# A change to a kernel

A Trainium2 kernel in raw Bass for eight cores. Each change is traced through the code before it is run; then its result is given, and at the end why.

## The inputs

From the reference program:

~~~python
kernel_name = 'mk_sandwich_d1_jaxref_1024_27425e'
def setup_inputs(seed: int = 0):
    np.random.seed(seed)
    _w = jnp.asarray
    def _L0_attn_setup():
        import jax, jax.numpy as jnp
        import numpy as np
        NUM_HEADS = 16
        WINDOW = 256
        def _sliding_window_attn(x, wq, wk, wv, wo):
            B, S, D = x.shape
            H, W = (NUM_HEADS, WINDOW)
            Dh = D // H
            nb = S // W
            def proj(w):
                y = (x @ w.T).reshape(B, nb, W, H, Dh)
                return y.transpose(0, 3, 1, 2, 4)
            q = proj(wq)
            k = proj(wk)
            v = proj(wv)
            zpad = jnp.zeros((B, H, 1, W, Dh), dtype=x.dtype)
            kpad = jnp.concatenate([zpad, k], axis=2)
            vpad = jnp.concatenate([zpad, v], axis=2)
            k2 = jnp.concatenate([kpad[:, :, :-1], kpad[:, :, 1:]], axis=3)
            v2 = jnp.concatenate([vpad[:, :, :-1], vpad[:, :, 1:]], axis=3)
            scores = jnp.einsum('bhjqd,bhjkd->bhjqk', q, k2) / jnp.sqrt(jnp.asarray(Dh, dtype=x.dtype))
            qi = jnp.arange(W)[:, None]
            ki = jnp.arange(2 * W)[None, :]
            band = (ki >= qi + 1) & (ki <= qi + W)
            kpos_ok = (jnp.arange(nb)[:, None, None] - 1) * W + ki[None] >= 0
            mask = band[None] & kpos_ok
            neg = jnp.finfo(scores.dtype).min
            scores = jnp.where(mask[None, None], scores, neg)
            attn = jax.nn.softmax(scores, axis=-1)
            out = jnp.einsum('bhjqk,bhjkd->bhjqd', attn, v2)
            out = out.transpose(0, 2, 3, 1, 4).reshape(B, S, D)
            return out @ wo.T
        key = jax.random.key(seed)
        k1, k2, k3, k4, k5 = jax.random.split(key, 5)
        B, S, D = (2, 4096, 1024)
        scale = 0.02
        return {'x': jax.random.normal(k1, (B, S, D), dtype=jnp.float32), 'wq': jax.random.normal(k2, (D, D), dtype=jnp.float32) * scale, 'wk': jax.random.normal(k3, (D, D), dtype=jnp.float32) * scale, 'wv': jax.random.normal(k4, (D, D), dtype=jnp.float32) * scale, 'wo': jax.random.normal(k5, (D, D), dtype=jnp.float32) * scale}
    _L0_attn_in = _L0_attn_setup()
    def _L0_ffn_setup():
        import jax, jax.numpy as jnp
        import numpy as np
        INPUT_SIZE = 1024
        OUTPUT_SIZE = 1024
        key = jax.random.key(seed)
        kx, kt, kp, ktn, kpn = jax.random.split(key, 5)
        x = jax.random.normal(kx, (8, 2048, INPUT_SIZE), dtype=jnp.float32)
        theta = jax.random.normal(kt, (INPUT_SIZE, OUTPUT_SIZE), dtype=jnp.float32) * 0.02
        phi = jax.random.normal(kp, (INPUT_SIZE, OUTPUT_SIZE), dtype=jnp.float32) * 0.02
        theta_noise = jax.random.normal(ktn, (INPUT_SIZE, OUTPUT_SIZE), dtype=jnp.float32) * 0.01
        phi_noise = jax.random.normal(kpn, (INPUT_SIZE, OUTPUT_SIZE), dtype=jnp.float32) * 0.01
        return {'x': x, 'theta': theta, 'phi': phi, 'theta_noise': theta_noise, 'phi_noise': phi_noise}
    _L0_ffn_in = _L0_ffn_setup()
    _d = {
        "L0_attn_x": _L0_attn_in["x"],
        "L0_attn_wq": _L0_attn_in["wq"],
        "L0_attn_wk": _L0_attn_in["wk"],
        "L0_attn_wv": _L0_attn_in["wv"],
        "L0_attn_wo": _L0_attn_in["wo"],
        "L0_ffn_theta": _L0_ffn_in["theta"],
        "L0_ffn_phi": _L0_ffn_in["phi"],
        "L0_ffn_theta_noise": _L0_ffn_in["theta_noise"],
        "L0_ffn_phi_noise": _L0_ffn_in["phi_noise"],
    }
    _x0 = _d["L0_attn_x"]
    _d["L0_attn_x"] = jax.random.normal(jax.random.fold_in(jax.random.key(seed), 1), (16, 2048, 1024), dtype=_x0.dtype)
    del _x0
    return _d
~~~

## The kernel

This version passes the check below. Parts that the changes do not touch are left out, as marked.

~~~python
import contextlib
import numpy as np
import ml_dtypes
import concourse.bass as bass
import concourse.mybir as mybir
from concourse.bass_utils import run_bass_kernel_spmd
F32 = mybir.dt.float32
BF16 = mybir.dt.bfloat16
AF = mybir.ActivationFunctionType
ALU = mybir.AluOpType
AX = mybir.AxisListType
D = 1024
DH = 64
W = 256
KC = 8
# ... lines 16 to 23 left out
class Prog:
# ... lines 25 to 28 left out
    def wait(self, *toks):
        for tok in toks:
            if tok is None:
                continue
            ctr, val = tok
            if self.seen.get(ctr, 0) < val:
                self.seen[ctr] = val
                self.ops.append((None, ctr.sem, val))
    def do(self, fn):
        self.ops.append((fn, None, 0))
    def inc(self, fn):
        self.ctr.v += 1
        self.ops.append((fn, self.ctr.sem, 1))
        return (self.ctr, self.ctr.v)
# ... lines 43 to 46 left out
    def turn(self, ctr, out, in_):
# ... lines 48 to 50 left out
    def emit(self, eng):
        for fn, sem, n in self.ops:
            if fn is None:
                eng.wait_ge(sem, n)
            elif sem is None:
# ... lines 56 to 58 left out
def build_nc(seqs=2, nblk=8):
    NB = seqs * nblk
# ... lines 61 to 64 left out
    w_d = [nc.dram_tensor(n, [D, D], F32, kind="ExternalInput").ap()
           for n in ["wkT", "wqT", "wvT", "woT"]]
    tr_d = [[nc.dram_tensor(n, [D, D], F32, kind="ExternalInput").ap() for n in p]
# ... lines 68 to 72 left out
    trig_d = nc.dram_tensor("trig", [2, 2, 128, KC * D], BF16).ap()
    sums_d = nc.dram_tensor("sums", [2, 2, 128, 8192], BF16).ap()
    with contextlib.ExitStack() as ctx:
        E = ctx.enter_context
        wreg = [E(nc.sbuf_tensor(f"wreg{i}", [128, 16384], BF16)) for i in range(4)]
        x_sb = E(nc.sbuf_tensor("x_sb", [128, 2048], F32))
        xth = E(nc.sbuf_tensor("xth", [128, 2048], BF16))
        xtl = E(nc.sbuf_tensor("xtl", [128, 2048], BF16))
        q_sb = E(nc.sbuf_tensor("q_sb", [128, 2048], F32))
        k_sb = E(nc.sbuf_tensor("k_sb", [128, 4096], F32))
        v_sb = E(nc.sbuf_tensor("v_sb", [128, 4096], F32))
        p_sb = E(nc.sbuf_tensor("p_sb", [128, 1536], F32))
        pt_sb = E(nc.sbuf_tensor("pt_sb", [128, 1536], F32))
        aoh = E(nc.sbuf_tensor("aoh", [128, 2048], BF16))
        aol = E(nc.sbuf_tensor("aol", [128, 2048], BF16))
        o_sb = E(nc.sbuf_tensor("o_sb", [128, 1024], F32))
        r_sb = E(nc.sbuf_tensor("r_sb", [128, 2048], F32))
        xnh = E(nc.sbuf_tensor("xnh", [128, 2048], BF16))
        mask = E(nc.sbuf_tensor("mask_s", [128, 256], F32))
        eye = E(nc.sbuf_tensor("eye_s", [128, 128], F32))
# ... lines 93 to 99 stand in the diff
        c_const = new("d_const")
        c_x = [new(f"d_x{i}") for i in range(2)]
        c_xt = [new(f"d_xt{i}") for i in range(2)]
        c_w = [new(f"d_w{i}") for i in range(6)]
# ... lines 104 to 107 left out
        c_ts = new("d_ts")
        c_cs = [new(f"d_cs{i}") for i in range(2)]
        c_res = [new(f"d_res{i}") for i in range(2)]
        c_y = [new(f"d_y{i}") for i in range(2)]
# ... lines 112 to 127 stand in the diff
                r0 = blk * W + tt * 128
                tok["x", tt] = sp.dma(c_x[tt], x_sb[:, tt * 1024:(tt + 1) * 1024], src[r0:r0 + 128, :])
        load_x(x_d, 0)
        sp.dma(c_const, cst[:], cst_d)
        sp.dma(c_const, eye[:], eye_d)
        t_const = sp.dma(c_const, mask[:], mask_d)
        ac.wait(t_const)
        ac.inc(lambda e: e.activation(stats[:, 220:221], eye[:, 0:1], AF.Copy))
        def ln_stats(src, base, i, waits):
            dv.wait(*waits)
# ... lines 138 to 142 left out
        def ln_rstd(base, n, t):
# ... lines 144 to 152 left out
            po.wait(t, t_const)
# ... lines 154 to 161 left out
        def ln_x(split=True):
# ... lines 163 to 170 left out
            def high(i):
                hi = xnh[:, i * 1024:(i + 1) * 1024]
                ac.wait(*tok["xn", i], tok.get("xt_done"))
                tok["xn", i] = (ac.inc(lambda e: e.activation(hi, halves[i], AF.Copy)),)
            def low(i):
                hi = xnh[:, i * 1024:(i + 1) * 1024]
                lo = x_sb[:].bitcast(BF16)[:, i * 2048:i * 2048 + 1024]
                th = tok["xn", i][0]
                dv.wait(th)
                tl = dv.inc(lambda e: e.scalar_tensor_tensor(
                    lo, halves[i], 1.0, hi, op0=ALU.mult, op1=ALU.subtract))
                tok["xn", i] = (th, tl)
            parts = [lambda: stat(0), lambda: stat(1), rstd, lambda: app(0), lambda: app(1)]
# ... lines 184 to 188 left out
        def xt_fill(f, waits):
            dsth, dstl = xts[0]
            b = TB[f % 2]
            pe.wait(*tok["xn", 0], *tok["xn", 1], t_const, *bfree[b])
            t = None
            for i in range(4):
                kc, tt = 2 * f + i // 2, i % 2
                t = pe.inc(lambda e, i=i, kc=kc, tt=tt, b=b: e.transpose(
                    bank[b][:, i * 128:(i + 1) * 128],
                    x_sb[:, tt * 1024 + kc * 128:tt * 1024 + (kc + 1) * 128], eye[:]))
            dh = dsth[:, f * 512:(f + 1) * 512]
            dl = dstl[:, f * 512:(f + 1) * 512]
            ac.wait(t, *waits)
            th = ac.inc(lambda e, b=b: e.activation(dh, bank[b][:], AF.Copy))
            dv.wait(th, *waits)
            tl = dv.inc(lambda e, b=b: e.scalar_tensor_tensor(
                dl, bank[b][:], 1.0, dh, op0=ALU.mult, op1=ALU.subtract))
            bfree[b] = (tl,)
            tok["xt", 0, f] = (th, tl)
            tok["xt_pe"] = t
# ... lines 209 to 216 left out
        def xt_first():
            dsth, dstl = xts[0]
            done = [None] * 4
# ... lines 220 to 226 left out
            for f in range(4):
                dh, dl = dsth[:, f * 512:(f + 1) * 512], dstl[:, f * 512:(f + 1) * 512]
                ac.wait(done[f])
                th = ac.inc(lambda e, f=f, dh=dh: e.activation(dh, bank[4 + f][:], AF.Copy))
                dv.wait(th)
                tl = dv.inc(lambda e, f=f, dh=dh, dl=dl: e.scalar_tensor_tensor(
# ... lines 233 to 236 left out
        def xt_rows(par, waits):
            xlo = x_sb[:].bitcast(BF16)
            sp.wait(*waits, *tok["xn", 0], *tok["xn", 1])
            for tt in range(2):
                for dst, src in zip(xts[par], (xnh[:, tt * 1024:(tt + 1) * 1024],
                                               xlo[:, tt * 2048:tt * 2048 + 1024])):
                    out = dst.rearrange("p (k t) -> p k t", t=256)[:, :, tt * 128:(tt + 1) * 128]
                    t = sp.turn(c_xt[par], out, src)
            for f in range(4):
                tok["xt", par, f] = (t,)
            tok["xt_done"] = t
# ... lines 248 to 276 stand in the diff
                dst = k_sb[:, o:o + 256]
                sc = 1.0
# ... lines 279 to 347 stand in the diff
                t = ln_stats(o_sb[:], LN_O, 0, [te])
                st["t"] = ln_rstd(LN_O, 1, t)
            def app():
                tn = ln_apply(o_sb[:], o_sb[:], LN_O, 0, st["t"])
                r = r_sb[:, tt * 1024:(tt + 1) * 1024]
                po.wait(tn, tok["r"])
                ta = po.inc(lambda e: e.tensor_tensor(r, r, o_sb[:], ALU.add))
                tok["o_free"] = ta
                r0 = g * W + tt * 128
                sp.wait(ta)
                tok["x2"] = sp.dma(c_x2, x2_d[r0:r0 + 128, :], r)
            return [stat, app]
        def tiles(g, qs):
            return (range(2 - qs, 3) if g % nblk == 0 else range(3))
        def unit(e, qs):
            return (2 * e + qs) * 384
        def scores(g, hp, qs):
# ... lines 365 to 372 stand in the diff
            if not j0 and g % 2 == 1:
                pieces.append((0, 384, 0, qs * 128))
            else:
                if not j0:
                    pieces.append((0, k0, (g - 1) % 2, qs * 128))
                pieces.append((max(k0, c0), 384, g % 2, max(k0, c0) - k0))
            t = None
            for n, (a, b, buf, tk) in enumerate(pieces):
                for e2 in range(2):
                    lq = q_sb[64 * e2:64 * e2 + 64, hp * 256 + qs * 128:hp * 256 + qs * 128 + 128]
# ... lines 383 to 391 left out
            for e2 in range(2):
                pu = p_sb[:, unit(e2, qs) + c0:unit(e2, qs) + c1]
                sc = bank[sbk[e2]][:, c0:c1]
# ... lines 395 to 403 left out
                ac.wait(tm, tok.get(("t", qs)))
# ... lines 405 to 410 left out
            po.wait(texp, tr)
# ... lines 412 to 415 left out
        def transposes(g, hp, qs):
            ps = tiles(g, qs)
            c0 = ps[0] * 128
            for e2 in range(2):
                u = unit(e2, qs)
                b = TB[e2]
                pe.wait(tok["p", e2, qs], *bfree[b])
                t = None
                for p in ps:
                    t = pe.inc(lambda e, p=p, u=u, b=b: e.transpose(
                        bank[b][:, p * 128:(p + 1) * 128], p_sb[:, u + p * 128:u + (p + 1) * 128], eye[:]))
                tok["t", qs] = t
                dst, src = pt_sb[:, u + c0:u + 384], bank[b][:, c0:384]
                if e2 == 0:
                    ac.wait(t, tok.get("av_last"))
                    te = ac.inc(lambda e, dst=dst, src=src: e.activation(dst, src, AF.Copy))
                else:
                    dv.wait(t, tok.get("av_last"))
                    te = dv.inc(lambda e, dst=dst, src=src: e.tensor_copy(dst, src))
                bfree[b] = (te,)
                tok["pt", e2, qs] = te
        def attend(g, hp):
            j0 = g % nblk == 0
            b, h0 = AB, (hp % 2) * 256
            pe.wait(*(tok["pt", e2, qs] for e2 in range(2) for qs in range(2)))
            pe.wait(tok["v", g, hp // 4], *bfree[b])
            pv, cv = ((g - 1) % 2) * 2048, (g % 2) * 2048
            t = None
            both = (0, 256)
            plan = [(cv, 256, 768, both), (cv + 1024, 640, 768, (128, 256))]
            if not j0:
                plan = [(pv + 1024, 128, 640, both), plan[0], (pv, 0, 128, (0, 128)), plan[1]]
            for n, (vo, a, z, (q0, q1)) in enumerate(plan):
                for e2 in range(2):
                    lv = v_sb[:, vo + (2 * hp + e2) * DH:vo + (2 * hp + e2 + 1) * DH]
                    base = e2 * 768
                    if q1 - q0 == 256:
                        rp = pt_sb[:, base + a:base + z].rearrange("p (a b) -> p a b", b=256)[:, :, 0:128]
                        out = bank[b][64 * e2:64 * e2 + 64, h0:h0 + 256].rearrange("p (a b) -> p a b", b=128)
                    else:
                        rp = pt_sb[:, base + a:base + z]
                        out = bank[b][64 * e2:64 * e2 + 64, h0 + q0:h0 + q1]
                    t = pe.inc(lambda e, lv=lv, rp=rp, out=out, s=(n == 0), z2=(n == len(plan) - 1):
                               e.matmul(out, lv, rp, start=s, stop=z2))
            tok["av", g, hp] = t
            tok["av_last"] = t
            if hp == 0:
                return None
            if hp == 1:
                return lambda: attend_out(g, aoh[:, 0:512], aol[:, 0:512], bank[b][:])
            cols = slice(hp * 256, (hp + 1) * 256)
            return lambda: attend_out(g, aoh[:, cols], aol[:, cols], bank[b][:, h0:h0 + 256])
        def attend_out(g, dh, dl, av):
            t = tok["av_last"]
            ac.wait(t, tok.get(("o_pe", g - 1)))
            th = ac.inc(lambda e: e.activation(dh, av, AF.Copy))
            dv.wait(t, th, tok.get(("o_pe", g - 1)))
            tl = dv.inc(lambda e: e.scalar_tensor_tensor(
                dl, av, 1.0, dh, op0=ALU.mult, op1=ALU.subtract))
            bfree[AB] = (th, tl)
            tok["ao", g] = (th, tl)
        def weight_load(which, c, stage, ctr, waits=()):
            src = w_d[which][c * 256:(c + 1) * 256, :].rearrange("(a p) d -> p a d", p=128)
            sp.wait(*waits)
            tok["wl", which, c] = sp.dma(ctr, stage.rearrange("p (a d) -> p a d", d=D), src)
        def tile_load(which, kc, stage, ctr):
            src = w_d[which][kc * 128:(kc + 1) * 128, :]
            tok["wl", which, kc // 2] = tok["wlt", kc] = sp.dma(ctr, stage, src)
        def tile_hi(which, kc, stage, waits=()):
            dh = wreg[which][:, kc * 1024:(kc + 1) * 1024]
            ac.wait(*waits)
            th = ac.inc(lambda e: e.activation(dh, stage, AF.Copy))
            tok["wh", which, kc // 2] = tok["wth", which, kc] = th
        def tile_lo(which, kc, stage):
            dh = wreg[which][:, kc * 1024:(kc + 1) * 1024]
            dl = wreg[which][:, 8192 + kc * 1024:8192 + (kc + 1) * 1024]
            th = tok["wth", which, kc]
            dv.wait(th)
            tl = dv.inc(lambda e: e.scalar_tensor_tensor(
                dl, stage, 1.0, dh, op0=ALU.mult, op1=ALU.subtract))
            tok["wt2", which, kc] = tok["wc", which, kc // 2] = tok["w", which] = (th, tl)
        def weight_hi(which, c, stage, waits=()):
            dh = wreg[which][:, c * 2048:(c + 1) * 2048]
            ac.wait(tok["wl", which, c], *waits)
            tok["wh", which, c] = ac.inc(lambda e: e.activation(dh, stage, AF.Copy))
        def weight_lo(which, c, stage, waits=()):
            dh = wreg[which][:, c * 2048:(c + 1) * 2048]
            dl = wreg[which][:, 8192 + c * 2048:8192 + (c + 1) * 2048]
            th = tok["wh", which, c]
            dv.wait(tok["wl", which, c], th, *waits)
            tl = dv.inc(lambda e: e.scalar_tensor_tensor(
                dl, stage, 1.0, dh, op0=ALU.mult, op1=ALU.subtract))
            tok["wc", which, c] = tok["w", which] = (th, tl)
        def weight_pair(which, c, stage, waits=()):
            weight_hi(which, c, stage, waits)
            weight_lo(which, c, stage, waits)
        def first_kq(which):
            t = [None] * 8
            for kc in range(KC):
                th, tl = tok.get(("wt2", which, kc), tok["wc", which, kc // 2])
                xh = xth[:, kc * 256:(kc + 1) * 256]
                xl = xtl[:, kc * 256:(kc + 1) * 256]
                for lows in range(2):
                    pe.wait(*((tl,) if lows else (th, *tok["xt", 0, kc // 2])))
                    for m in range(8):
                        if kc == 0 and lows == 0:
                            pe.wait(*bfree[m])
                        terms = three(wh(which, kc, m * 128, 128), wl(which, kc, m * 128, 128), xh, xl)
                        for i in ((2,) if lows else (0, 1)):
                            a, r = terms[i]
                            f = lambda e, m=m, a=a, r=r, s=(kc == 0 and i == 0), z=(kc == 7 and i == 2): \
                                e.matmul(bank[m][:, 0:256], a, r, start=s, stop=z)
                            if kc == 7 and i == 2:
                                t[m] = pe.inc(f)
# ... lines 530 to 536 stand in the diff
            a, b = r_sb[:, 0:1024], r_sb[:, 1024:2048]
            return [lambda: trig_load(which, kc, c0, a, b), lambda: None, lambda: None,
                    lambda: trig_sum(which, a, b), lambda: trig_sin(which, a, b),
# ... lines 540 to 543 left out
        def trig_load(which, kc, c0, a, b):
            sp.wait(tok.get("x2"), tok.get("trig_free"), tok.get("wo_stage"))
            for n, dst in enumerate((a, b)):
                for i in range(2):
                    r0 = (kc + 4 * i) * 128
                    src = tr_d[which][n][r0:r0 + 128, :].rearrange("p (j c) -> p j c", j=2)[:, :, c0:c0 + 256]
# ... lines 550 to 558 left out
        def trig_sin(which, a, b):
            ac.wait(tok["trig_sum"], t_const)
# ... lines 561 to 565 left out
        def quarter_sums(a, b, n):
            q = lambda v, i, w=1: v[:, i * 256:(i + w) * 256]
            dv.wait(tok["trig_sin"], tok.get("quarters"))
# ... lines 569 to 578 left out
        def trig_high(v):
            ac.wait(tok["trig_sin"], tok.get("quarters"), tok.get("o_free"), tok.get("trig_st"))
            tok["trig_hi"] = ac.inc(lambda e: e.activation(obf[:, 0:1024], v, AF.Copy))
        def trig_low(v):
            th = tok["trig_hi"]
            dv.wait(th)
            tok["trig_lo"] = dv.inc(lambda e: e.scalar_tensor_tensor(
                obf[:, 1024:2048], v, 1.0, obf[:, 0:1024], op0=ALU.mult, op1=ALU.subtract))
        def trig_store(which, kc, c0):
            sp.wait(tok["trig_hi"], tok["trig_lo"])
            for n in range(2):
                for i in range(2):
                    o = (kc + 4 * i) * D
                    dst = trig_d[which, n, :, o:o + D].rearrange("p (j c) -> p j c", j=2)[:, :, c0:c0 + 256]
                    src = obf[:, n * 1024 + i * 512:n * 1024 + (i + 1) * 512].rearrange("p (j c) -> p j c", j=2)
                    tok["trig_st"] = sp.dma(c_ts, dst, src)
            tok["o_free"] = tok["trig_st"]
        def sums_store(which, kc, c0):
            tok["trig_free"] = tok["trig_lo"]
            sp.wait(tok["trig_hi"], tok["trig_lo"])
            for n in range(2):
                dst = sums_d[which, n].rearrange("p (q k) -> p q k", q=4)[:, :, kc * 512 + c0:kc * 512 + c0 + 256]
                src = obf[:, n * 1024:(n + 1) * 1024].rearrange("p (q c) -> p q c", q=4)
                tok["trig_st"] = sp.dma(c_ts, dst, src)
            tok["o_free"] = tok["trig_st"]
        def load_res(g):
            sp.wait(tok.get("x2"), tok.get("trig_free"), tok.get("wo_stage"))
# ... lines 606 to 610 left out
        sq, mg = f32v[:, 4096:6144], f32v[:, 6144:8192]
        def load_trig(waits):
            sp.wait(*waits)
            for r in range(2):
                for n in range(2):
                    tok["wt", r] = sp.dma(c_cs[r], wreg[r][:, n * 8192:(n + 1) * 8192], trig_d[r, n])
        def load_resid2(b):
            sp.wait(tok.get(("y", b % 2)))
            for tt in range(2):
                r0 = b * W + tt * 128
# ... lines 621 to 662 stand in the diff
                dv.wait(te)
                t = dv.inc(lambda e: e.tensor_add(m, m, sqh))
                ac.wait(t)
                st["t"] = ac.inc(lambda e: e.activation(m, m, AF.Sqrt))
            def stat():
                dv.wait(st["t"])
                o = LN_M[tt] + nh * 6
                st["t"] = dv.inc(lambda e: e.bn_stats(stats[:, o:o + 6], m))
                if fin:
                    st["t"] = ln_rstd(LN_M[tt], 1, st["t"])
            def app():
                row = tt * 1024
                dst = res[b % 2][:, row:row + 1024]
                both = mg[:, row:row + 1024]
                r0 = b * W + tt * 128
                for h in (1, 0):
                    mh, rh = both[:, h * 512:(h + 1) * 512], dst[:, h * 512:(h + 1) * 512]
                    tn = ln_apply(mh, mh, LN_M[tt], 0, st["t"])
                    q = (dv, po)[h]
                    q.wait(tn, tok["res", b % 2])
                    ta = q.inc(lambda e, rh=rh, mh=mh: e.tensor_tensor(rh, rh, mh, ALU.add))
                    tok["mg", tt, h] = ta
                for h in (0, 1):
                    sp.wait(tok["mg", tt, h])
                    tok["y", b % 2] = sp.dma(c_y[b % 2], y_d[r0:r0 + 128, h * 512:(h + 1) * 512],
                                             dst[:, h * 512:(h + 1) * 512])
            return [root, stat, app] if fin else [root, stat]
# ... lines 690 to 702 left out
        def load_sums(r, waits):
            sp.wait(*waits)
            for n in range(2):
                tok["ws", r] = sp.dma(c_ws[r], sums[r][n], sums_d[r, n])
        def rows_parts(b):
# ... lines 708 to 719 left out
            def diff(out, i0, i1, op, *waits):
                dv.wait(*waits)
# ... lines 722 to 728 left out
            def high(key, dst, src, *waits):
                ac.wait(*waits)
                st["h", key] = ac.inc(lambda e: e.activation(dst, src, AF.Copy))
            def low(key, dst, src, hi, *waits):
                dv.wait(st["h", key], *waits)
# ... lines 734 to 776 left out
        def wino(b):
            par = b % 2
            bk, st = {}, {}
            def product(r, name, xp, wp):
                first = (r, name) not in bk
                if first:
                    bk[r, name] = dense_bank()
                    pe.wait(*bfree[bk[r, name]])
# ... lines 785 to 787 left out
                pe.wait(tok["wx", par, kind, p], tok["wt", r])
# ... lines 789 to 806 left out
            def keep(r, name, n, t):
                ac.wait(t, tok.get(("hold", n)))
# ... lines 809 to 815 left out
            def square(r, tt, nh, src, t):
                dst = part(r, tt, nh)
                ac.wait(t, tok.get(("mg", tt, nh)))
# ... lines 819 to 822 left out
            def total(r, name, n, tt, nh, t):
                dst, src = part(r, tt, nh), bank[bk[r, name]]
                dv.wait(t, st["keep", n], tok.get(("mg", tt, nh)))
# ... lines 826 to 862 left out
        def run(steps, n):
            for _ in range(min(n, len(steps))):
                steps.pop(0)()
# ... lines 866 to 869 left out
        for kc, ctr in ((0, c_w[0]), (1, c_w[5])):
# ... lines 871 to 877 left out
        for kc in range(2):
# ... lines 879 to 888 left out
        if NB > 1:
            for f in ln_x(False):
                f()
        st_o = [(r_sb[:], c_w[4]), (v_sb[:, 2048:4096], c_w[5])]
        for c in range(2):
            weight_load(3, c, *st_o[c])
        for c in range(4):
# ... lines 896 to 913 stand in the diff
            return ([lambda: wo_tile(k0, False)]
                    + [lambda k=k: (wo_tile(k, True), wo_tile(k + 1, False)) for k in range(k0, k0 + 3)]
                    + [lambda: wo_tile(k0 + 3, True)])
        later += [lambda: None] * 5 + wo_parts(0)
        later += [lambda c=c: weight_load(3, c, *st_o[c % 2], tok["wc", 3, c - 2]) for c in (2, 3)]
        later += [lambda: None] * 4 + wo_parts(4)
        pend, done = [], 5
# ... lines 921 to 982 stand in the diff
                    elif g + 2 == NB:
                        load_x(x2_d, 0, [*gone, tok["x2"]])
                    elif NB > 1:
                        load_x(x2_d, 1, [*gone, tok["x2"]])
                if s == 2 and g > 0:
                    chunks = range((g - 1) * 16 // (NB - 2), min(g * 16 // (NB - 2), 16))
                    for i in chunks:
                        later += trig_chunk(i)
                    done = 5 if len(chunks) < 2 else 6
# ... lines 992 to 995 left out
                if s == (2 if last else done) and NB > 1:
                    later += ln_x()
                if s == 7 and g == NB - 2:
                    load_trig([tok["trig_st"], tok["kq", 0, g + 1, 7], tok["kq", 1, g + 1, 7]])
                if s == 1 and last:
                    sp.wait(tok["v", g, 1])
                    load_resid2(0)
                if s == 6 and last:
                    while later:
                        later.pop(0)()
# ... lines 1006 to 1014 stand in the diff
        load_sums(0, [tok["o_pe", NB - 1]])
# ... lines 1016 to 1032 stand in the diff
            for n, f in enumerate(wino(b)):
                f()
                if later:
                    later.pop(0)()
                if n > 0:
                    run(rows, 1)
        while later:
            later.pop(0)()
        sp.wait(tok["y", 0], tok.get(("y", 1)))
# ... lines 1042 to 1103 left out
~~~

## The check

Each version is built for the chip and then run in the instruction-level simulator with its race detector on. The run must end, and the outputs must be finite and agree with the reference within bounds. A version can fail by a data race, a semaphore race, a deadlock, NaN or inf, wrong values, a read of memory that it has not written, or a refusal by the build. The simulator fills memory that was never written with NaN and refuses most reads of bytes that still belong to an earlier tile.

## Change 1, to the kernel above

~~~diff
--- before.py
+++ after.py
@@ -93,7 +93,7 @@
         cst = E(nc.sbuf_tensor("cst_s", [128, 8], F32))
         stats = E(nc.sbuf_tensor("stats", [128, 224], F32))
         bank = [E(nc.psum_tensor(f"pb{i}", [128, 512], F32)) for i in range(8)]
-        DB, SB, TB, AB = (0, 1), (2, 3, 4), (5, 6), 7
+        SB, TB, AB = (1, 2, 3, 4), (5, 6), 7
         def new(name):
             return Ctr(E(nc.semaphore(name)))
         pe, dv, ac, po, sp = (Prog(new(n)) for n in ["s_pe", "s_dv", "s_ac", "s_po", "s_sp"])
@@ -112,16 +112,38 @@
         c_ws = [new(f"d_ws{i}") for i in range(2)]
         c_xw = [new(f"d_xw{i}") for i in range(4)]
         tok = {}
-        bfree = {b: () for b in range(8)}
-        turn = {"d": 0, "s": 0, "banks": DB, "staged": True}
+        bfree = {b: () for b in (*range(8), "low", "high")}
+        turn = {"d": 0, "h": 0, "staged": True}
         def wh(r, kc, c0, n):
             return wreg[r][:, kc * 1024 + c0:kc * 1024 + c0 + n]
         def wl(r, kc, c0, n):
             return wreg[r][:, 8192 + kc * 1024 + c0:8192 + kc * 1024 + c0 + n]
         def dense_bank():
-            b = turn["banks"][turn["d"] % len(turn["banks"])]
+            b = turn["d"] % 8
             turn["d"] += 1
             return b
+        def half_bank():
+            turn["h"] ^= 1
+            return (("low", bank[0][:, 0:256]), ("high", bank[0][:, 256:512]))[turn["h"]]
+        def unit_steps(waits, pairs, done):
+            st = {}
+            def step(half):
+                if half == 0:
+                    st["b"] = half_bank()
+                    pe.wait(*waits(), *bfree[st["b"][0]])
+                key, out = st["b"]
+                t = None
+                for i in range(12 * half, 12 * half + 12):
+                    toks, a, r = pairs[i]
+                    pe.wait(*toks())
+                    f = lambda e, a=a, r=r, i=i: e.matmul(out, a, r, start=(i == 0), stop=(i == 23))
+                    if i == 23:
+                        t = pe.inc(f)
+                    else:
+                        pe.do(f)
+                if half == 1:
+                    bfree[key] = (done(out, t),)
+            return [lambda: step(0), lambda: step(1)]
         def load_x(src, blk, waits=()):
             sp.wait(*waits)
             for tt in range(2):
@@ -248,29 +270,13 @@
         def three(hi_a, lo_a, hi_b, lo_b):
             return [(hi_a, hi_b), (hi_a, lo_b), (lo_a, hi_b)]
         def kq_steps(g, m, which):
-            st = {}
-            def step(half):
-                if half == 0:
-                    st["b"] = dense_bank()
-                    pe.wait(*tok["w", which], *bfree[st["b"]])
-                b = st["b"]
-                t = None
-                for kc in range(4 * half, 4 * half + 4):
-                    pe.wait(*tok["xt", 0, kc // 2])
-                    xh = xth[:, kc * 256:(kc + 1) * 256]
-                    xl = xtl[:, kc * 256:(kc + 1) * 256]
-                    for i, (a, r) in enumerate(three(wh(which, kc, m * 128, 128),
-                                                     wl(which, kc, m * 128, 128), xh, xl)):
-                        f = lambda e, a=a, r=r, s=(kc == 0 and i == 0), z=(kc == 7 and i == 2): \
-                            e.matmul(bank[b][:, 0:256], a, r, start=s, stop=z)
-                        if kc == 7 and i == 2:
-                            t = pe.inc(f)
-                        else:
-                            pe.do(f)
-                if half == 1:
-                    kq_out(g, m, which, b, t)
-            return [lambda: step(0), lambda: step(1)]
-        def kq_out(g, m, which, b, t):
+            pairs = []
+            for kc in range(KC):
+                xh, xl = (v[:, kc * 256:(kc + 1) * 256] for v in (xth, xtl))
+                pairs += [(lambda kc=kc: tok["xt", 0, kc // 2], a, r) for a, r in three(
+                    wh(which, kc, m * 128, 128), wl(which, kc, m * 128, 128), xh, xl)]
+            return unit_steps(lambda: tok["w", which], pairs, lambda out, t: kq_out(g, m, which, out, t))
+        def kq_out(g, m, which, src, t):
             ac.wait(t, tok.get(("s", g - 1, m)))
             if which == 0:
                 o = m * 512 + (g % 2) * 256
@@ -279,69 +285,45 @@
             else:
                 dst = q_sb[:, m * 256:(m + 1) * 256]
                 sc = 0.125
-            te = ac.inc(lambda e: e.activation(dst, bank[b][:, 0:256], AF.Copy, scale=sc))
-            bfree[b] = (te,)
+            te = ac.inc(lambda e: e.activation(dst, src, AF.Copy, scale=sc))
             tok["kq", which, g, m] = te
+            return te
+        def tok_pairs(hi, lo, which, tt, n4, toks):
+            pairs = []
+            for kc in range(KC):
+                c = kc * 256 + tt * 128
+                pairs += [(lambda kc=kc: toks(kc), a, r) for a, r in three(
+                    hi[:, c:c + 128], lo[:, c:c + 128], wh(which, kc, n4 * 256, 256),
+                    wl(which, kc, n4 * 256, 256))]
+            return pairs
         def v_steps(g, nh):
-            st = {}
-            def step(k2):
-                if k2 == 0:
-                    st["b"] = (dense_bank(), dense_bank())
-                    pe.wait(*tok["w", 2], *bfree[st["b"][0]], *bfree[st["b"][1]])
-                pe.wait(*tok["xt", 0, k2])
-                last = [None, None]
-                for kc in (2 * k2, 2 * k2 + 1):
-                    for tt in range(2):
-                        b = st["b"][tt]
-                        xh = xth[:, kc * 256 + tt * 128:kc * 256 + (tt + 1) * 128]
-                        xl = xtl[:, kc * 256 + tt * 128:kc * 256 + (tt + 1) * 128]
-                        for i, (a, r) in enumerate(three(xh, xl, wh(2, kc, nh * 512, 512),
-                                                         wl(2, kc, nh * 512, 512))):
-                            f = lambda e, a=a, r=r, b=b, s=(kc == 0 and i == 0), \
-                                z=(kc == 7 and i == 2): e.matmul(bank[b][:], a, r, start=s, stop=z)
-                            if i == 2:
-                                last[tt] = pe.inc(f)
-                            else:
-                                pe.do(f)
-                tok["v_pe", k2] = last[1]
-                if k2 == 3:
-                    for tt in range(2):
-                        b = st["b"][tt]
-                        dst = v_sb[:, (g % 2) * 2048 + tt * 1024 + nh * 512:
-                                   (g % 2) * 2048 + tt * 1024 + (nh + 1) * 512]
-                        dv.wait(last[tt], tok.get(("av", g - 1, 4 * nh + 3)), tok.get("wo_hi"))
-                        te = dv.inc(lambda e, b=b, dst=dst: e.tensor_copy(dst, bank[b][:]))
-                        bfree[b] = (te,)
-                        tok["v", g, nh] = te
-            return [lambda k2=k2: step(k2) for k2 in range(4)]
-        def o_steps(g, tt, nh):
-            st = {}
-            def step(third):
-                if third == 0:
-                    st["b"] = dense_bank()
-                    pe.wait(*tok["w", 3], *tok["ao", g], *bfree[st["b"]])
-                b = st["b"]
-                pairs = []
-                for kc in range(KC):
-                    ah = aoh[:, kc * 256 + tt * 128:kc * 256 + (tt + 1) * 128]
-                    al = aol[:, kc * 256 + tt * 128:kc * 256 + (tt + 1) * 128]
-                    pairs += three(ah, al, wh(3, kc, nh * 512, 512), wl(3, kc, nh * 512, 512))
-                t = None
-                for i in range(8 * third, 8 * third + 8):
-                    a, r = pairs[i]
-                    f = lambda e, a=a, r=r, i=i: e.matmul(bank[b][:], a, r, start=(i == 0), stop=(i == 23))
-                    if i == 23:
-                        t = pe.inc(f)
-                    else:
-                        pe.do(f)
-                if third == 2:
-                    tok["o_pe", g] = t
-                    ac.wait(t, tok.get("o_free"))
-                    te = ac.inc(lambda e: e.activation(o_sb[:, nh * 512:(nh + 1) * 512], bank[b][:], AF.Copy))
-                    bfree[b] = (te,)
-                    if nh == 1:
-                        later.extend(ln_o(g, tt, te))
-            return [lambda k=k: step(k) for k in range(3)]
+            def done(tt, n4, out, t):
+                o = (g % 2) * 2048 + tt * 1024 + n4 * 256
+                ac.wait(t, tok.get(("av", g - 1, 4 * nh + 3)), *tok.get("wo_st", ()))
+                te = ac.inc(lambda e: e.activation(v_sb[:, o:o + 256], out, AF.Copy))
+                tok["v", g, nh], tok["v_pe"] = te, t
+                return te
+            steps = []
+            for tt in range(2):
+                for n4 in (2 * nh, 2 * nh + 1):
+                    steps += unit_steps(lambda: tok["w", 2],
+                                        tok_pairs(xth, xtl, 2, tt, n4, lambda kc: tok["xt", 0, kc // 2]),
+                                        lambda out, t, tt=tt, n4=n4: done(tt, n4, out, t))
+            return steps
+        def o_steps(g, tt):
+            def done(n4, out, t):
+                tok["o_pe", g] = t
+                ac.wait(t, tok.get("o_free"))
+                te = ac.inc(lambda e: e.activation(o_sb[:, n4 * 256:(n4 + 1) * 256], out, AF.Copy))
+                if n4 == 3:
+                    later.extend(ln_o(g, tt, te))
+                return te
+            steps = []
+            for n4 in range(4):
+                steps += unit_steps(lambda: (*tok["w", 3], *tok["ao", g]),
+                                    tok_pairs(aoh, aol, 3, tt, n4, lambda kc: ()),
+                                    lambda out, t, n4=n4: done(n4, out, t))
+            return steps
         def ln_o(g, tt, te):
             st = {"t": te}
             def stat():
@@ -365,8 +347,7 @@
             j0 = g % nblk == 0
             ps = tiles(g, qs)
             c0, c1 = ps[0] * 128, 384
-            sbk = [SB[(turn["s"] + e2) % 3] for e2 in range(2)]
-            turn["s"] += 2
+            sbk = SB[2 * qs:2 * qs + 2]
             pe.wait(tok["kq", 0, g, hp], tok["kq", 1, g, hp], *bfree[sbk[0]], *bfree[sbk[1]])
             pieces = []
             k0 = 256 - qs * 128
@@ -530,7 +511,8 @@
                             else:
                                 pe.do(f)
             for m in range(8):
-                kq_out(0, m, which, m, t[m])
+                bfree[m] = (kq_out(0, m, which, bank[m][:, 0:256], t[m]),)
+            bfree["low"] = bfree["high"] = bfree[0]
         obf = o_sb[:].bitcast(BF16)
         def trig_chunk(i):
             which, kc, c0 = i // 8, i % 8 // 2, i % 2 * 256
@@ -621,42 +603,23 @@
                 tok["res", b % 2] = sp.dma(c_res[b % 2], res[b % 2][:, tt * 1024:(tt + 1) * 1024],
                                            x2_d[r0:r0 + 128, :])
         def f_steps(b, tt, nh, r):
-            st = {}
             fh, fl = xts[b % 2]
-            def step(third):
-                if third == 0:
-                    st["b"] = dense_bank()
-                    pe.wait(tok["wt", r], *bfree[st["b"]])
-                bk = st["b"]
-                pairs = []
-                for kc in range(KC):
-                    ah = fh[:, kc * 256 + tt * 128:kc * 256 + (tt + 1) * 128]
-                    al = fl[:, kc * 256 + tt * 128:kc * 256 + (tt + 1) * 128]
-                    pairs += three(ah, al, wh(r, kc, nh * 512, 512), wl(r, kc, nh * 512, 512))
-                t = None
-                for i in range(8 * third, 8 * third + 8):
-                    a, rr = pairs[i]
-                    pe.wait(*tok["xt", b % 2, i // 6])
-                    f = lambda e, a=a, rr=rr, i=i: e.matmul(bank[bk][:], a, rr, start=(i == 0), stop=(i == 23))
-                    if i == 23:
-                        t = pe.inc(f)
-                    else:
-                        pe.do(f)
-                if third == 2:
+            def done(n4, out, t):
+                o = tt * 1024 + n4 * 256
+                dst = (sq if r == 0 else mg)[:, o:o + 256]
+                tok["f_pe", b % 2] = t
+                ac.wait(t, tok.get(("mg", tt, nh)))
+                te = ac.inc(lambda e: e.activation(dst, out, AF.Square))
+                if r == 1 and n4 % 2 == 1:
                     o = tt * 1024 + nh * 512
-                    dst = (sq if r == 0 else mg)[:, o:o + 512]
-                    tok["f_pe", b % 2] = t
-                    ac.wait(t, tok.get(("mg", tt, nh)))
-                    te = ac.inc(lambda e: e.activation(dst, bank[bk][:], AF.Square))
-                    bfree[bk] = (te,)
-                    if r == 1:
-                        parts = ln_m(b, tt, nh, nh == 1, dst, sq[:, o:o + 512], te)
-                        if turn["staged"]:
-                            later.extend(parts)
-                        else:
-                            for f in parts:
-                                f()
-            return [lambda k=k: step(k) for k in range(3)]
+                    later.extend(ln_m(b, tt, nh, nh == 1, mg[:, o:o + 512], sq[:, o:o + 512], te))
+                return te
+            steps = []
+            for n4 in (2 * nh, 2 * nh + 1):
+                steps += unit_steps(lambda: (tok["wt", r],),
+                                    tok_pairs(fh, fl, r, tt, n4, lambda kc: tok["xt", b % 2, kc // 2]),
+                                    lambda out, t, n4=n4: done(n4, out, t))
+            return steps
         def ln_m(b, tt, nh, fin, m, sqh, te):
             st = {}
             def root():
@@ -896,18 +859,19 @@
             weight_pair(2, c, st_a[c][0], tok["w", 1])
         first_kq(1)
         steps = v_steps(0, 0)
+        run(steps, 4)
+        scores(0, 0, 0)
         run(steps, 2)
-        scores(0, 0, 0)
-        run(steps, 1)
         scores(0, 0, 1)
-        run(steps, 1)
+        run(steps, 2)
         later = []
         def wo_tile(kc, low):
             c, h = kc // 2, kc % 2
             stage = st_o[c % 2][0][:, h * 1024:(h + 1) * 1024]
             if low:
                 tile_lo(3, kc, stage)
-                tok["wo_hi"], tok["wo_stage"] = tok["w", 3]
+                tok["wo_st"] = tok["w", 3]
+                tok["wo_stage"] = tok["w", 3][1]
             else:
                 tile_hi(3, kc, stage, [tok["wl", 3, c], *(x for i in range(4) for x in tok["wc", 2, i])])
         def wo_parts(k0):
@@ -921,62 +885,55 @@
         for g in range(NB):
             last = g == NB - 1
             for s in range(HP):
-                dense = []
                 if s == 0:
                     dense = v_steps(g, 1)
-                    if g > 0:
-                        dense += o_steps(g - 1, 0, 0) + o_steps(g - 1, 0, 1)
+                    outs = o_steps(g - 1, 0) + o_steps(g - 1, 1) if g > 0 else []
+                    dense, outs = (dense + outs[:4], outs[4:]) if g > 0 else (dense[:6], dense[6:])
                     if not last:
                         nextkq = [f for m in range(8) for w in range(2) for f in kq_steps(g + 1, m, w)]
                     else:
                         pend = ffn(0)
-                elif s == 1 and g > 0:
-                    dense = o_steps(g - 1, 1, 0) + o_steps(g - 1, 1, 1)
+                elif s == 1:
+                    dense = outs
                 elif s < 7 and not last:
-                    n = (5 if s < 5 else 6) if g == 0 else (7 if s in (2, 6) else 6)
+                    n = 7 if s in (2, 6) else 6
                     dense, nextkq = nextkq[:n], nextkq[n:]
                 elif last:
                     n = -(-len(pend) // (8 - s))
                     dense, pend = pend[:n], pend[n:]
                 else:
                     dense = v_steps(g + 1, 0)
-                def fill(f):
-                    if s == 0 and g == 0 and NB > 1:
-                        xt_fill(f, [tok.get(("v_pe", f))])
-                def nxt(qs):
-                    if s < 7:
-                        scores(g, s + 1, qs)
-                    elif not last:
-                        scores(g + 1, 0, qs)
                 def go(n):
-                    if later:
-                        later.pop(0)()
+                    for k in (n - n // 2, n // 2):
+                        if later and (k or not n):
+                            later.pop(0)()
+                        run(dense, k)
+                        n = 1
+                n = len(dense)
+                transposes(g, s, 0)
+                go(n // 4)
+                if s == 1 and g == 0 and NB > 1:
                     run(dense, n)
-                per = {4: [1, 1, 1, 1, 0], 5: [1, 1, 1, 1, 1], 6: [1, 1, 1, 1, 2],
-                       7: [1, 2, 1, 1, 2]}.get(len(dense), [2, 2, 2, 2, 2])
-                if len(dense) == 4 and s in (2, 3, 4, 5, 6):
-                    per = [1, 1, 1, 0, 1]
-                transposes(g, s, 0)
-                go(per[0])
-                fill(0)
-                nxt(0)
-                go(per[1])
+                    xt_fill(0, [tok["v_pe"]])
+                    xt_fill(1, [tok["v_pe"]])
                 transposes(g, s, 1)
-                go(per[2])
-                fill(1)
-                nxt(1)
-                go(per[3])
-                fill(2)
-                fill(3)
+                go((n + 1) // 4)
+                if s == 1 and g == 0 and NB > 1:
+                    xt_fill(2, [tok["v_pe"]])
+                    xt_fill(3, [tok["v_pe"]])
+                if s < 7 or not last:
+                    for qs in range(2):
+                        scores(*((g, s + 1) if s < 7 else (g + 1, 0)), qs)
+                go((n + 2) // 4)
                 if s == 0 and g > 0:
-                    xt_rows(0, [tok["v", g, 1], tok["v_pe", 3]])
+                    xt_rows(0, [tok["v", g, 1], tok["v_pe"]])
                 evict = attend(g, s)
                 if s > 1:
                     evict()
-                go(per[4])
+                go((n + 3) // 4)
                 if s == 1:
                     evict()
-                if s == 0:
+                if s == (0 if g > 0 else 1):
                     gone = [tok["xt_done"] if g > 0 else tok["xt_pe"]]
                     if g + 2 < NB:
                         load_x(x_d, g + 2, gone)
@@ -1006,9 +963,8 @@
                     next_rows(0)
         load_sums(1, [tok["av_last"]])
         steps = ffn(1)
-        run(steps, 3)
-        for n, f in enumerate(o_steps(NB - 1, 0, 0) + o_steps(NB - 1, 0, 1)
-                              + o_steps(NB - 1, 1, 0) + o_steps(NB - 1, 1, 1)):
+        run(steps, 4)
+        for f in o_steps(NB - 1, 0) + o_steps(NB - 1, 1):
             f()
             if later:
                 later.pop(0)()
@@ -1016,17 +972,16 @@
         while later:
             run(steps, 1)
             later.pop(0)()
-        turn["banks"] = DB + SB[:2]
         tok["wino", 0] = tok["wino", 1] = tok["o_pe", NB - 1]
         tok["s_rows"], tok["a_rows"] = (tok["x2"], tok["o_free"]), tok["xt_done"]
         rows = rows_parts(2)
-        run(steps, len(steps) - 17)
+        run(steps, len(steps) - 22)
         while steps:
             run(steps, 1)
             run(rows, 1)
             if later:
                 later.pop(0)()
-        turn["banks"] = tuple(range(8))
+        bfree[0] = (*bfree["low"], *bfree["high"])
         for b in range(2, NB):
             load_resid2(b)
             rows = rows_parts(b + 1) if b + 1 < NB else []
~~~

### Trace

1. Hunks in order.
- Banks: `DB` disappears, `SB` becomes (1,2,3,4), and bank 0 is left for dense work.
- `bfree` gains "low" and "high". `dense_bank` becomes modulo 8. `half_bank` hands out bank 0 columns 0:256 and 256:512 in turn. `unit_steps` runs 24 matmuls as two steps of 12.
- `kq_steps`, `v_steps`, `o_steps` and `f_steps` are rebuilt on `unit_steps`, each unit 256 columns wide. Eviction of v moves from VectorE to ScalarE.
- `scores` takes banks by `qs`: 1,2 or 3,4.
- `first_kq` seeds `bfree[m]` and the two half keys.
- Startup runs v(0,0) as 4+2+2 steps, and `wo_st` replaces `wo_hi`.
- In the main loop the dense lists, the order of fills, `go` and the x reload for g=0 all change.
- In the tail the step counts change, and `bfree[0]` collects both halves before `wino`.

2. New operands. A unit writes `[128, 256]` F32 into half of one bank, which is legal for a matmul. ScalarE reads PSUM and writes SBUF, which is legal. `wo_st` is a tuple set in `wo_tile`, and `wo_stage` is still the `tl` token. No SBUF tensor grows.

3. Can two accumulation groups be open in bank 0 at once? The Trainium skill's PSUM page says a `first_mm` matmul clears written bits over the whole bank in the quadrants it touches. Units are issued in list order. `nextkq` is cut 7+6+6+6+7 = 32, and a cut unit resumes first in the next list. `outs` is cut after 4 steps, an even number. `run(steps, 4)` before the last `o_steps` is two whole units. In the printed lists no second unit starts while one is open, so the bits survive.

4. Can TensorE write bank 0 while ScalarE reads it? Unit A uses "high" and ends with `bfree[key] = (done(out, t),)`, where ScalarE's `te` follows `ac.wait(t, ...)`. Unit B begins with `pe.wait(*waits(), *bfree[st["b"][0]])`, and that key is "low", whose token is from the eviction one unit before A. Nothing makes B wait for A's `te`. ScalarE therefore reads columns 256:512 of bank 0 while TensorE may write columns 0:256 on the same partitions. The same PSUM page states that disjoint columns of one bank and quadrant still collide, for a TensorE write against a ScalarE read. This is a bank conflict with no ordering. The old code put consecutive units in banks 0 and 1.

5. Wo staging in `v_sb[:, 2048:4096]`. v(1,0) is the first writer of that half, at g=0, s=7. `later` holds 5+5+2+4+5 = 21 entries. `go` pops once for each nonzero half: s=0 with 6 steps gives go(1),(1),(2),(2) = 6 pops. s=1 gives go(0),(0),(1),(1) = 4, s=2 gives 7, and s=3 gives 6, for 23 in all. Every wo tile is emitted by s=3, and `*tok.get("wo_st", ())` carries the final tokens.

6. xt for block 1 at g=0. `outs` holds v(0,1)'s last two steps. `run(dense, n)` finishes them before `xt_fill(0, [tok["v_pe"]])`, so the token names the last reader of `xth`. For g>0 the s=0 list has 8+4 = 12 steps. Three calls of go(3) run 9, so v(g,1) ends before `xt_rows`.

7. k and q overwrites. kq(g+1,7) occupies steps 28 to 31. At s=6, steps 25, 26 and 27 run before `scores(g, 7)`, and its evictions come after. `tok.get(("s", g - 1, m))` can then find that token; its setter is in left-out lines.

8. `o_sb` holds one token tile, and tt=1 overwrites tt=0. Its guard is `ac.wait(t, tok.get("o_free"))`, looked up when `done` is emitted. For block g-1, `tok["o_free"] = ta` is set in `app` of `ln_o`, which waits in `later`. Is `app` popped before tt=1's first `done`?

9. Take g=1, s=1. `outs` has 16 entries: tt=0 units end at 1, 3, 5 and 7, and tt=1's n4=0 ends at 9. Entries 0 to 3 went to s=0, so `dense` is entries 4 to 15, n=12, and each `go(3)` loops k over (2, 1).
- First go: pop, entries 4 and 5, pop, entry 6.
- Second go: pop, entries 7 and 8. Entry 7 is n4=3 of tt=0 and does `later.extend(ln_o(g, tt, te))`, which appends stat and app.
- Then one pop, which is at best `stat`, then entry 9.
Entry 9 calls `done(0, ...)` for tt=1 with `app` still unemitted. `o_free` is therefore absent or an older token.

10. Consequence. ScalarE's copy into `o_sb[:, 0:256]` for tt=1 waits on its own matmul and a stale token. `ln_apply(o_sb[:], o_sb[:], LN_O, 0, st["t"])` and the GpSimd add that reads `o_sb[:]` are emitted afterwards for tt=0. They wait on tokens taken before that copy was emitted. The body of `ln_apply` is left out, but `app` passes it only `st["t"]`, and ScalarE's earlier copy cannot wait on an increment of a later `app`. The write does not wait for those accesses, and it has no order against `stat`'s reads of `o_sb[:]`, emitted just before entry 9. If the write lands first, tt=0 also gets tt=1's columns.

11. Was this closed before? The old tt=0 ended in s=0's last go. s=1 then popped stat, ran 2, popped app, and ran the step that completes tt=1's first unit. With nothing else queued, `o_free` was fresh just in time. In the new tail each step is followed by a pop: stat after 7, app after 8, then 9, so that place is fine. The fault sits in the main loop for each g from 1 on.

12. Waits. All tokens are emitted before they are waited on, and the printed order shows no cycle. `evict` at s=1 comes after all 12 steps, so `("o_pe", g - 1)` is the final one.

13. Weighing. Two unordered pairs stand: TensorE and ScalarE on the halves of bank 0, possible from the first v units, and the `o_sb` overwrite at g=1, s=1, which follows from the pop count whatever the timing. Wrong values could follow from the second, but a race detector should meet the unordered access first. The forecast is a data race.

Verdict before the run: it fails with a data race (chance of passing: 4 in 100).

### Result

The version failed with a data race.

~~~text
PsumBankConflict: PSUM bank conflict (core 0): Activation READ(pb0) and the earlier PE WRITE(pb0) both use PSUM bank 0, partitions 0-31, and nothing orders them: the earlier instruction is PE instruction #445 and engine Activation is only synchronized with PE instructions through #424.
Prior Instruction I-1552 :  PE Matmult out=[dt.float32@pb0_set:[[512, 128], [1, 256]]] in=[dt.bfloat16@wreg2_set+6400:[[16384, 128], [1, 256]], dt.bfloat16@xtl_set+1536:[[2048, 128], [1, 128]]] start_tensor_calc=False stop_tensor_calc=False tile_size=(128, 128) tile_position=(0, 0) 
Current Instruction I-26539 : ACT Activation out=[dt.float32@v_sb_set:[[4096, 128], [1, 256]]] in=[dt.float32@pb0_set+256:[[512, 128], [1, 256]], 0, 1, 0] func=ActivationFunctionType.Copy  update:S[s_ac]++1
  F
~~~

## Trying a fix

Step 4 found it. Activation READ(pb0) at +256 evicts the first v unit from "high"; the PE write, `wreg2`+6400 with `xtl`+1536, is the second unit's 21st matmul, #445 = 424 + 21, into "low". PE must await both halves' evictions. Steps 9 and 10 need `app` emitted before tt=1's first `done`.

~~~diff
--- before.py
+++ after.py
@@ -131,5 +131,5 @@
                 if half == 0:
                     st["b"] = half_bank()
-                    pe.wait(*waits(), *bfree[st["b"][0]])
+                    pe.wait(*waits(), *bfree["low"], *bfree["high"])
                 key, out = st["b"]
                 t = None
@@ -313,4 +313,6 @@
         def o_steps(g, tt):
             def done(n4, out, t):
+                while later and tt == 1 and n4 == 0:
+                    later.pop(0)()
                 tok["o_pe", g] = t
                 ac.wait(t, tok.get("o_free"))
~~~

Each unit now starts after the eviction of the unit before it, so bank 0 never has two engines at once. Draining `later` emits tt=0's `app` before ScalarE looks up `o_free` for tt=1, in the loop and in the tail. Both waits name tokens already emitted, so no cycle should arise. The drain keeps the queue's order. The main risk is another stale token in the regrouped lists, above all around the left-out `ffn` and row code. Chance of passing: 77 in 100.

The patched version passed the check.

The run confirms the patched version in the simulator; it was not run on a chip. It cures the bank conflict: each unit waits for the eviction before it, giving up the overlap of a unit with that eviction, which the halves offered. The newer of the two tokens covers the older, since ScalarE runs the evictions in order. No run tested the drain of `later` alone, so the `o_sb` half is unproven.

## Why change 1 failed

The deciding rule is the Trainium skill's PSUM page, confirmed by the message: TensorE and ScalarE may not be in one bank and quadrant together, even at disjoint columns. A matmul into one half must therefore be ordered after the evictions of both halves, on the quadrants they share. In the earlier passing kernel `DB = (0, 1)` kept successive groups in different banks.

On a chip the results could be wrong wherever the two accesses overlap in time: the page measured the collision error, and says a colliding reader mostly gets wrong data.

The trace in hindsight. The forecast was right; step 4 decided it. The result settles that doubt only.

Step 11 is false in "popped stat, ran 2, popped app": for six steps `per` is [1, 1, 1, 1, 2], so one step ran between the pops, and `app` was out one step early. Step 5's "once for each nonzero half" is false: `(k or not n)` lets `go(0)` pop once; its total of 23 stands.

Steps 8 and 9, the pop count behind the `o_sb` overwrite, recount correctly, but no run reported it. Step 10 rests in part on the left-out `ln_apply`, and its "They wait on tokens taken before that copy was emitted" is false of the GpSimd add: `po.wait(tn, tok["r"])` waits on `tn`, which `app` makes after that copy. In the patched version the drain of `later` emits tt=0's `app` before tt=1's first `done` looks up `o_free`, in the main loop and in the tail. Step 7 leaned on a left-out setter.

To carry over. When a change splits one PSUM bank into column halves with separate free tokens, check that every matmul into one half is ordered against the other half's eviction on the quadrants they share, because collisions go by bank and quadrant.
